# A change to a kernel

A Trainium2 kernel in raw Bass. Each change is traced through the code before it is run; then its result is given, and at the end why.

## The inputs

From the reference program:

~~~python
kernel_name = 'mk_decoder_preln_d1_seqx_r8_14d6cb'
~~~

The reference program's inputs, by name, type and shape:

~~~text
x: float32 [8, 128, 256]
ctx_2048: float32 [8, 128, 256]
L0_attn_W_dq: float32 [256, 128]
L0_attn_W_uq: float32 [128, 224]
L0_attn_W_qr: float32 [128, 32]
L0_attn_W_dkv: float32 [256, 170]
L0_attn_W_ukv: float32 [170, 480]
L0_attn_W_kr: float32 [256, 32]
L0_attn_W_o: float32 [256, 256]
L0_attn_q_ln_w: float32 [128]
L0_attn_q_ln_b: float32 [128]
L0_attn_kv_ln_w: float32 [170]
L0_attn_kv_ln_b: float32 [170]
L0_xattn_Wh: float32 [2, 128, 128]
L0_xattn_wg_w: float32 [256, 256]
L0_xattn_wo_w: float32 [256, 256]
L0_xattn_gn_gamma: float32 [256]
L0_xattn_gn_beta: float32 [256]
L0_ffn_gate_w: float32 [16, 256]
L0_ffn_w_gate_up: float32 [16, 256, 352]
L0_ffn_w_down: float32 [16, 176, 256]
L0_ffn_shared_gate_up: float32 [256, 704]
L0_ffn_shared_down: float32 [352, 256]
~~~

## The kernel

This version passes the check below. Parts that the changes do not touch are left out, as marked.

~~~python
import numpy as np
import concourse.bass as bass
from concourse import mybir
from contextlib import ExitStack
T = 128
B = 8
D = 256
KD = D // 128
H, DH = 16, 16
HN = 14
NOPE = HN * DH
ROPE = (H - HN) * DH
QP = D // 2
KP = 2 * D // 3
KPH = KP // 2
MW = QP + KP + 2 * ROPE
QW = D + ROPE
CH = 4
NC = H // CH
HD = 128
XH = D // HD
E = 16
I = 176
IH = I // 2
SI = 2 * I
SLOTS = 2 * B * T
# ... lines 27 to 32 stand in the diff
EARLY = 6
C_ID, C_ROPE, C_HEAD, C_DECAY = 0, 128, 128 + 4 * DH, 128 + 4 * DH + 8
C_IOTA = C_DECAY + XH * T
C_N = C_IOTA + E
R_THR, R_LOW, R_BLK, R_SLOT, R_TOK, R_DUMMY = (int(v) for v in np.cumsum([0, B, E * E, BLOCKS, T, 2 * B]))
R_N = R_DUMMY + BLOCKS
def constants():
# ... lines 40 to 42 left out
    freqs = (1.0 / 10000.0 ** (np.arange(0, DH, 2, dtype=np.float32) / DH)).astype(np.float32)
    ang = p.astype(np.float32)[:, None] * freqs[None, :]
    cos, sin = np.cos(ang), np.sin(ang)
    c[:, C_ROPE:C_ROPE + 4 * DH] = np.concatenate([cos, cos, cos, cos, -sin, sin, -sin, sin], 1)
    c[:, C_HEAD:C_HEAD + 8] = p[:, None] // DH == np.arange(8)[None, :]
# ... lines 48 to 54 left out
def routing_constants():
# ... lines 56 to 58 left out
    c[:, R_LOW:R_LOW + E * E] = (np.arange(E)[None, :] < np.arange(E)[:, None]).reshape(1, -1)
# ... lines 60 to 65 left out
def bf16_constants():
    p = np.arange(128)
    c = np.concatenate([np.where(p[None, :] <= p[:, None], 0.0, MASKED), p[:, None] < p[None, :]], 1)
    return c.astype(mybir.dt.np(mybir.dt.bfloat16))
def decoder_layer(nc, x, ctx_in, table, table_b, table_r, w_m, w_q, w_kv, w_out, ln_q, ln_kv, wh, wg, wo, gn,
# ... lines 71 to 74 left out
    with ctx:
        def sb(name, shape, dt=f32):
            return ctx.enter_context(nc.sbuf_tensor(name, shape, dt))
        def sem(name):
            return ctx.enter_context(nc.semaphore(name))
# ... lines 80 to 82 left out
        wm_s = sb("wm_s", [128, KD, MW])
        idf = tab[:, C_ID:C_ID + 128]
# ... lines 85 to 90 left out
        wkv_s = sb("wkv_s", [KPH, 2, NOPE + D])
# ... lines 92 to 106 left out
        cv_s = sb("cv_s", [128, B, XH, HD])
        kbd = sb("kbd", [128, 2, 2, 8, T])
        xh = sb("xh", [128, 2, D])
        xT = sb("xT", [128, 2, KD, T])
        lat = sb("lat", [128, 2, QP + KP])
# ... lines 112 to 130 stand in the diff
        ve = sb("ve", [128, 2, 2, 1])
        rs = sb("rs", [128, 2, 2, 1])
        agp = sb("agp", [128, 2, 2, 2, 2])
        vep = sb("vep", [128, 2, 2, 2])
        rsp = sb("rsp", [128, 2, 2, 2])
# ... lines 136 to 140 left out
        bank = [ctx.enter_context(nc.psum_tensor(f"bank{i}", [128, 512], f32)) for i in range(8)]
        NX = 3
        XPARTS = [(0, 1), (1, 3), (3, 8)]
        ld_x = [sem(f"ld_x{i}") for i in range(NX)]
        (ld_table, ld_table_b, ld_w_m, ld_w_q, ld_w_kv, ld_ln, ld_w_out, ld_ctx0, ld_ctx1, ld_wh,
         ld_wg_wo, ld_gate, ld_shared, ld_gate_up, ld_down) = [sem(n) for n in (
            "ld_table ld_table_b ld_w_m ld_w_q ld_w_kv ld_ln ld_w_out ld_ctx0 ld_ctx1 ld_wh ld_wg_wo ld_gate "
            "ld_shared ld_gate_up ld_down").split()]
        ld_table_r, ld_identity = sem("ld_table_r"), sem("ld_identity")
# ... lines 150 to 171 stand in the diff
            "dve_decayed pe_mix dve_mix_var pool_mix_rstd dve_mix_normed pe_mix_T act_mix_T pool_gated "
            "pe_cross_out dve_x2_var pool_x2_rstd dve_ffn_in pe_ffn_in_T act_ffn_in_T pe_logits").split()]
        act_x2, pe_shared_up = sem("act_x2"), sem("pe_shared_up")
        (dve_logits, act_router_exp, dve_top2, pe_counts, dve_block_experts) = [sem(n) for n in (
            "dve_logits act_router_exp dve_top2 pe_counts dve_block_experts").split()]
        dve_slot_hot, pe_slot_table, dve_rows, dma_ffn_in = [sem(n) for n in "dve_slot_hot pe_slot_table dve_rows dma_ffn_in".split()]
        (pe_shared_gate, act_shared_silu, dve_shared_hidden, pe_shared_T, act_shared_T, pe_shared_down,
         dve_shared_added) = [sem(n) for n in (
            "pe_shared_gate act_shared_silu dve_shared_hidden pe_shared_T act_shared_T pe_shared_down "
            "dve_shared_added").split()]
        dma_gathered = [sem(f"dma_gathered{i}") for i in range(RB)]
        dma_scattered = [sem(f"dma_scattered{i}") for i in range(RB)]
        (pe_block_T, dve_block_T, pe_expert_up, act_expert_silu, dve_hidden, pe_hidden_T, act_hidden_T,
         pe_expert_down, dve_expert_out) = [sem(n) for n in (
            "pe_block_T dve_block_T pe_expert_up act_expert_silu dve_hidden pe_hidden_T act_hidden_T "
            "pe_expert_down dve_expert_out").split()]
        dma_token_outputs = [sem(f"dma_token_outputs{i}") for i in range(B)]
        dve_first_sum, dve_second_sum, dma_out = sem("dve_first_sum"), sem("dve_second_sum"), sem("dma_out")
# ... lines 190 to 195 left out
        ptr = [prT[:].rearrange("p r h t -> p (r h t)"), 0]
        qtr = [qkT[:].rearrange("p r h t -> p (r h t)"), 0]
        qkr = [qk[:].rearrange("p r t -> p (r t)"), 0]
# ... lines 199 to 201 left out
        yT = [xT, bxT]
        zT = [oT, prr[0][:, 0:KD * 2 * T].rearrange("p (k b t) -> p k b t", k=KD, b=2)]
# ... lines 204 to 234 left out
        yg = [half.rearrange("p (r k d) -> p r k d", r=B // 2, k=2) for half in
# ... lines 236 to 246 left out
        def _(sp):
# ... lines 248 to 258 left out
            sp.dma_start(wkv_s[:], w_kv.rearrange("(k p) n -> p k n", p=KPH)).then_inc(ld_w_kv, 16)
# ... lines 260 to 263 left out
            sp.dma_start(wout_s[:], w_out.rearrange("(k p) n -> p k n", p=128)).then_inc(ld_w_out, 16)
# ... lines 265 to 279 left out
            sp.wait_ge(pe_scores, NC * B)
# ... lines 281 to 287 left out
                sp.wait_ge(dma_scattered[r], 16 * len(range(r, BLOCKS, RB)))
            for t in range(B):
                sp.dma_start(yg[t],
                             expert_out[0:SLOTS, :].rearrange("(k b p) d -> b p k d", k=2, b=B)[t]).then_inc(dma_token_outputs[t], 16)
            sp.wait_ge(dma_out, 16 * B)
# ... lines 293 to 299 stand in the diff
                nc.gpsimd.tensor_tensor(rs[:, kind, b % 2, :], ve[:, kind, b % 2, :], halfpow[:, 0:1],
                                        ALU.pow).then_inc(done, 1)
            def rsqrt_latent(b):
                pool.wait_ge(dve_latents_var, b + 1)
                nc.gpsimd.tensor_tensor(rs2[:, b % 2, :], ve2[:, b % 2, :], halfpow[:], ALU.pow).then_inc(pool_latents_rstd, 1)
            def expand(b, g):
                pool.wait_ge(act_qk_T, b + 1)
                if b >= 2:
                    pool.wait_ge(pe_scores, NC * (b - 2) + 2 * (g + 1))
                nc.gpsimd.tensor_tensor(
# ... lines 310 to 319 stand in the diff
                    rsqrt_latent(i + 2)
                if tiles(i + 1):
                    expand(i + 1, 0)
                if 0 < i + 3 < B:
                    rsqrt(LX, i + 3, dve_x_var, pool_x_rstd)
                if tiles(i + 1):
                    expand(i + 1, 1)
            def rsqrt_pair(kind, q, ready, done):
                pool.wait_ge(ready, q + 1)
                nc.gpsimd.tensor_tensor(rsp[:, kind, q % 2, :], vep[:, kind, q % 2, :], halfpow[:], ALU.pow).then_inc(done, 1)
            def gate_mix(q):
# ... lines 331 to 334 left out
                nc.gpsimd.tensor_tensor(zT[q % 2][:], qx_s[:, 2 * q:2 * q + 2, 0:KD, :].rearrange("p b k t -> p k b t"),
                                        yT[q % 2][:], ALU.mult).then_inc(pool_gated, 1)
# ... lines 337 to 349 left out
            for f in range(2):
                last = nc.gpsimd.tensor_tensor(
                    num_b[:, f].rearrange("p (k t) b -> p k t b", k=2), num.rearrange("p (k t) b -> p k t b", k=2),
                    tabr[:, R_TOK + f * B:R_TOK + (f + 1) * B].unsqueeze(1).unsqueeze(3).to_broadcast([128, 2, B, BLOCKS]),
                    ALU.mult)
# ... lines 355 to 370 left out
        def _(pe):
            mm, tr = nc.tensor.matmul, nc.tensor.transpose
            def front_transpose(b):
                pe.wait_ge(dve_x_normed, b + 1)
                if b >= 5:
                    pe.wait_ge(act_cross_queries, b - 4)
                for k in range(KD):
                    last = tr(bank[5][:, k * T:(k + 1) * T], xh[:, b % 2, k * 128:(k + 1) * 128], idf)
                last.then_inc(pe_x_T, 1)
            def front_project(b):
                pe.wait_ge(act_x_T, b + 1)
                if b >= 1:
                    pe.wait_ge(dve_queries, b)
                for k in range(KD):
                    last = mm(bank[4][:, 0:MW], xT[:, b % 2, k, :], wm_s[:, k, :], start=k == 0, stop=k == KD - 1)
                last.then_inc(pe_latents, 1)
            def latent_transpose(b):
                pe.wait_ge(dve_latents_normed, b + 1)
                tr(bank[4][:, 0:T], lat[:, b % 2, 0:QP], idf)
                for k in range(2):
                    last = tr(bank[4][0:KPH, (k + 1) * T:(k + 2) * T],
                              lat[:, b % 2, QP + k * KPH:QP + (k + 1) * KPH], idf)
# ... lines 393 to 400 stand in the diff
                mm(bank[4][:, 0:QW], cqT[:, b % 2, :], wq_s[:], start=True, stop=True).then_inc(pe_queries, 1)
            def qk_transpose(b):
                pe.wait_ge(dve_queries, b + 1)
                pe.wait_ge(act_keys_values, b + 1)
                pe.wait_ge(act_x_T, min(b + 2, B))
                for k in range(4):
                    last = tr(bank[5][:, k * T:(k + 1) * T], qk[:, b % 2, k * 128:(k + 1) * 128], idf)
                last.then_inc(pe_qk_T, 1)
            def scores(n):
                b, c = n // NC, n % NC
                g = c // 2
                if c == 0:
                    pe.wait_ge(act_qk_T, b + 1)
                if c % 2 == 0:
                    pe.wait_ge(pool_keys_spread, 2 * b + g + 1)
                if n >= 2:
                    pe.wait_ge(dve_masked, n - 1)
                h0 = (c % 2) * CH
                o = bank[n % 2][:].rearrange("p (h k) -> p h k", h=CH)
                mm(o, qkT[:, b % 2, g, :], kbd[:, b % 2, g, h0:h0 + CH, :], start=True, stop=True).then_inc(pe_scores, 1)
            def prob_transpose(n):
                pe.wait_ge(act_exp, n + 1)
                if n >= 1:
                    pe.wait_ge(act_probs_T, n)
                for h in range(CH):
                    last = tr(bank[2][:, h * T:(h + 1) * T], pr_s[:, n % 2, h, :], idf)
                last.then_inc(pe_probs_T, 1)
            def weigh_values(n):
                b, c = n // NC, n % NC
# ... lines 430 to 454 stand in the diff
            def cross_transpose(b):
                pe.wait_ge(dve_x1_normed, b + 1)
                for k in range(KD):
                    last = tr(out_bank(b)[:, k * T:(k + 1) * T], xb[:, b % 2, k * 128:(k + 1) * 128], idf)
                last.then_inc(pe_x1_T, 1)
            def cross_queries(b):
                pe.wait_ge(act_x1_T, b + 1)
                pe.wait_ge(act_qk_T, min(b + 4, B))
                if b == B - 1:
                    pe.wait_ge(dve_masked, NC * B)
                for h in range(XH):
                    last = mm(bank[5 if b < B - 1 else 1][:, h * T:(h + 1) * T], wh_s[:, h, :], qx_s[:, b, XH + h, :],
                              start=True, stop=True)
                last.then_inc(pe_cross_queries, 1)
            def cross_scores(b):
                pe.wait_ge(act_cross_queries, b + 1)
                for h in range(XH):
                    last = mm(bank[7][:, h * T:(h + 1) * T], ck_s[:, h, b, :], qx_s[:, b, h, :],
                              start=b == 0 and h == 0, stop=b == B - 1, skip_group_check=True)
                last.then_inc(pe_cross_scores, 1)
            def ctx_part(g, step):
                if step == 0:
                    pe.wait_ge((ld_ctx0, ld_ctx1)[g], 16)
                    for h in range(XH):
                        for j in range(4):
                            last = tr(bank[6 + h][:, j * T:(j + 1) * T], cs[:, 4 * g + j, h * HD:(h + 1) * HD], idf)
                        last.then_inc(pe_ctx_T, 1)
                if step == 1:
                    pe.wait_ge(ld_wh, 16)
                    for h in range(XH):
# ... lines 485 to 487 left out
                        mm(bank[h][:], wh_s[:, h, :], cT[:, h, :, :], start=True, stop=True).then_inc(pe_ctx_keys, 1)
                if step == 2:
                    pe.wait_ge(act_ctx_keys, XH * (g + 1))
                    for j in range(4):
                        for h in range(XH):
                            last = mm(bank[1 + j // 2][:, (j % 2) * D + h * HD:(j % 2) * D + (h + 1) * HD],
# ... lines 494 to 496 left out
            def gates(q, m):
                if q < 2 and m == 0:
                    pe.wait_ge(act_gates, 1) if q else pe.wait_ge(dve_queries, B)
                if q == 3 and m == 0:
                    pe.wait_ge(act_cross_queries, B - 1)
                for k in range(KD):
                    last = mm(bank[gate_bank[q]][:, 2 * m * T:2 * (m + 1) * T], wg_s[:, k, m * 128:(m + 1) * 128],
# ... lines 504 to 506 left out
            def cross_residual(q):
                if q == 0:
                    pe.wait_ge(act_x1_T, B - 1)
                if q >= 2:
                    pe.wait_ge(act_x2, q - 1)
                mm(bank[cross_bank[q % 2]][:], idf, x1_s[:, 2 * q:2 * q + 2, :].rearrange("p b d -> p (b d)"),
                   start=True, stop=False, skip_group_check=True)
            tiles = lambda b: 0 <= b < B
            def attention(n):
                if 0 <= n < NC * B:
                    scores(n)
                if 0 <= n - 2 < NC * B:
                    prob_transpose(n - 2)
                if 0 <= n - 3 < NC * B:
# ... lines 521 to 541 left out
            for i in range(B):
# ... lines 543 to 545 left out
                attention(NC * i)
                if tiles(i + 1):
                    keys_values(i + 1)
                if tiles(i + 2):
                    front_transpose(i + 2)
                if i == 0:
                    pe.wait_ge(act_ctx_values, 4)
                attention(NC * i + 1)
                if tiles(i - 2):
                    out_project(i - 2)
# ... lines 556 to 561 stand in the diff
                    cross_transpose(i - 2)
                if tiles(i - 3):
                    cross_scores(i - 3)
                if i == B - 2:
                    gates(0, 0)
                attention(NC * i + 3)
                if i == B - 2:
# ... lines 569 to 576 stand in the diff
                    cross_queries(i - 2)
            out_project(B - 2)
# ... lines 579 to 588 stand in the diff
            gates(2, 0)
            gates(2, 1)
            cross_transpose(B - 1)
            cross_queries(B - 1)
            gates(3, 0)
            cross_scores(B - 1)
            cross_residual(0)
            def cross_mix(q):
                pe.wait_ge(dve_decayed, 1)
                o = bank[mix_bank[q]][:].rearrange("p (b h e) -> p b h e", b=2, h=XH)
                for h in range(XH):
                    last = mm(o[:, :, h, :], aT[:, h, :], cv_s[:, 2 * q:2 * q + 2, h, :],
                              start=h == 0, stop=h == XH - 1, skip_group_check=True)
                last.then_inc(pe_mix, 1)
            def mix_transpose(q):
                pe.wait_ge(dve_mix_normed, q + 1)
                pe.wait_ge(act_mix_T, q) if q else pe.wait_ge(act_gates, 3)
                for b in range(2):
                    for k in range(KD):
                        last = tr(bank[2][:, (2 * k + b) * T:(2 * k + b + 1) * T],
                                  yh[q % 2][:, b, k * 128:(k + 1) * 128], idf)
                last.then_inc(pe_mix_T, 1)
            def cross_out(q):
                pe.wait_ge(pool_gated, q + 1)
                for b in range(2):
                    for k in range(KD):
                        last = mm(bank[cross_bank[q % 2]][:, b * D:(b + 1) * D], zT[q % 2][:, k, b, :], wo_s[:, k, :],
                                  start=False, stop=b == 1 and k == KD - 1, skip_group_check=True)
                last.then_inc(pe_cross_out, 1)
            def ffn_transpose(q):
# ... lines 619 to 621 left out
                for b in range(2):
                    for k in range(KD):
                        last = tr(bank[4][:, (2 * k + b) * T:(2 * k + b + 1) * T],
                                  x1_s[:, 2 * q + b, k * 128:(k + 1) * 128], idf)
                last.then_inc(pe_ffn_in_T, 1)
            def router(q):
                pe.wait_ge(act_ffn_in_T, q + 1)
                for b in (2 * q, 2 * q + 1):
                    for k in range(KD):
                        last = mm(bank[5][:, b * E:(b + 1) * E], xfT[:, k, b, :], gate_s[:, k, :],
                                  start=k == 0, stop=k == KD - 1)
                last.then_inc(pe_logits, 1)
            def shared_gate(b):
                pe.wait_ge(act_ffn_in_T, b // 2 + 1)
                pe.wait_ge(dve_shared_hidden, b - 1) if b >= 2 else pe.wait_ge(act_x2, (b + 1) * PAIRS // 2)
                for k in range(KD):
                    last = mm(bank[shared_bank[b % 2][0]][:, 0:SI], xfT[:, k, b, :], sgu_s[:, k, 0:SI],
                              start=k == 0, stop=k == KD - 1)
                last.then_inc(pe_shared_gate, 1)
            def shared_up(b):
                for k in range(KD):
                    last = mm(bank[shared_bank[b % 2][1]][:, 0:SI], xfT[:, k, b, :], sgu_s[:, k, SI:2 * SI],
                              start=k == 0, stop=k == KD - 1)
                last.then_inc(pe_shared_up, 1)
            def shared_transpose(b):
                pe.wait_ge(dve_shared_hidden, b + 1)
                pe.wait_ge(act_shared_T, b) if b else pe.wait_ge(act_ffn_in_T, PAIRS)
                for k in range(3):
                    r = min(128, SI - k * 128)
                    last = tr(bank[4][0:r, k * T:(k + 1) * T], sh[:, b % 2, k * 128:k * 128 + r], idf)
                last.then_inc(pe_shared_T, 1)
            def shared_down(b):
# ... lines 654 to 656 left out
                for k in range(3):
                    r = min(128, SI - k * 128)
                    last = mm(bank[0][:, 0:D], shT[0:r, b % 2, k, :], sdn_s[0:r, k, :], start=k == 0, stop=k == 2)
                last.then_inc(pe_shared_down, 1)
            def count_pairs():
# ... lines 662 to 664 left out
                for t in range(B - 1):
                    mm(rank[:, (t + 1) * E:].rearrange("p (t e) -> p t e", e=E), onesb[:],
                       mb[:, t:t + 1, :].to_broadcast([128, B - 1 - t, E]), start=t == 0, stop=False,
                       skip_group_check=True)
                mm(rank, trib, mb[:].rearrange("p t e -> p (t e)"), start=False, stop=True, skip_group_check=True)
# ... lines 670 to 714 left out
            def step(i, j, nth):
                par = j % 2
# ... lines 717 to 796 left out
                shared_down(b)
        @block.scalar
        def _(act):
            copy = lambda o, i: nc.scalar.activation(o, i, ACT.Copy)
            def exps(n):
# ... lines 802 to 810 stand in the diff
                if b >= 2:
                    act.wait_ge(pe_qk_T, b - 1)
# ... lines 813 to 824 stand in the diff
                    act.wait_ge(pe_latents, b - 1)
                copy(xT[:, b % 2, :, :].rearrange("p k t -> p (k t)"), bank[5][:, 0:D]).then_inc(act_x_T, 1)
            def qkT_out(b):
                act.wait_ge(pe_qk_T, b + 1)
                if b >= 2:
                    act.wait_ge(pe_scores, NC * (b - 1))
                    act.wait_ge(pool_keys_spread, 2 * (b - 1))
                copy(qkT[:, b % 2, :, :].rearrange("p k t -> p (k t)"), bank[5][:, 0:4 * T]).then_inc(act_qk_T, 1)
            def prT_out(n):
                act.wait_ge(pe_probs_T, n + 1)
                if n >= 2:
                    act.wait_ge(pe_weighed, n - 1)
                copy(prT[:, n % 2, :, :].rearrange("p k t -> p (k t)"), bank[2][:]).then_inc(act_probs_T, 1)
            def x1T_out(b):
                act.wait_ge(pe_x1_T, b + 1)
                copy(qx_s[:, b, XH:XH + KD, :].rearrange("p k t -> p (k t)"),
                     bank[3 if b < B - 1 else 0][:, 0:D]).then_inc(act_x1_T, 1)
            def queries_out(b):
                act.wait_ge(pe_cross_queries, b + 1)
                copy(qx_s[:, b, 0:XH, :].rearrange("p k t -> p (k t)"),
                     bank[5 if b < B - 1 else 1][:, 0:XH * T]).then_inc(act_cross_queries, 1)
            def gates_out(q):
                act.wait_ge(pe_gates, q + 1)
                act.wait_ge(pe_cross_scores, 2 * (q + 1))
                nc.scalar.activation(qx_s[:, 2 * q:2 * q + 2, 0:KD, :], bank[gate_bank[q]][:].rearrange("p (k b t) -> p b k t", k=KD, b=2),
                                     ACT.Relu).then_inc(act_gates, 1)
            def latents_out(b):
# ... lines 852 to 854 left out
                nc.scalar.activation(cqT[:, b % 2, :], bank[4][:, 0:T], ACT.Identity, scale=lnq_s[:, 0:1], bias=lnq_s[:, 1:2])
                for k in range(2):
                    last = nc.scalar.activation(ckvT[:, b % 2, k, :], bank[4][0:KPH, (k + 1) * T:(k + 2) * T],
                                                ACT.Identity, scale=lnkv_s[:, k, 0:1], bias=lnkv_s[:, k, 1:2])
                last.then_inc(act_latents, 1)
            def ctx_out(g, step):
                if step == 0:
                    for h in range(XH):
# ... lines 863 to 865 left out
                        copy(cT[:, h, :, :].rearrange("p j t -> p (j t)"), bank[6 + h][:]).then_inc(act_ctx_T, 1)
                if step == 1:
                    for h in range(XH):
                        act.wait_ge(pe_ctx_keys, XH * g + h + 1)
                        copy(ck_s[:, h, 4 * g:4 * g + 4, :].rearrange("p j t -> p (j t)"), bank[h][:]).then_inc(act_ctx_keys, 1)
                if step == 2:
                    for j in range(2):
                        act.wait_ge(pe_ctx_values, 2 * g + j + 1)
                        copy(cv_s[:, 4 * g + 2 * j:4 * g + 2 * j + 2, :, :].rearrange("p j h t -> p (j h t)"),
                             bank[1 + j][:]).then_inc(act_ctx_values, 1)
            tiles = lambda b: 0 <= b < B
            def attention(n):
                if 0 <= n - 2 < NC * B:
                    prT_out(n - 2)
                if 0 <= n < NC * B:
# ... lines 881 to 894 left out
            for i in range(B):
                attention(NC * i)
                if tiles(i + 1):
                    kv_out(i + 1)
                if tiles(i + 2):
# ... lines 900 to 913 stand in the diff
                if i == B - 2:
                    gates_out(0)
                if tiles(i - 2):
                    queries_out(i - 2)
            attention(NC * B)
# ... lines 919 to 925 stand in the diff
            queries_out(B - 1)
            gates_out(3)
            def yT_out(q):
                act.wait_ge(pe_mix_T, q + 1)
                if q >= 2:
                    act.wait_ge(pool_gated, q - 1)
                for k in range(KD):
                    last = nc.scalar.activation(yT[q % 2][:, k, :, :].rearrange("p b t -> p (b t)"),
                                                bank[2][:, 2 * k * T:2 * (k + 1) * T],
                                                ACT.Identity, scale=gn_s[:, k, 0:1], bias=gn_s[:, k, 1:2])
                last.then_inc(act_mix_T, 1)
            def xfT_out(q):
                act.wait_ge(pe_ffn_in_T, q + 1)
                copy(xfT[:, :, 2 * q:2 * q + 2, :], bank[4][:].rearrange("p (k b t) -> p k b t", k=KD, b=2)).then_inc(act_ffn_in_T, 1)
            def x2_out(q):
                act.wait_ge(pe_cross_out, q + 1)
                copy(x_s[:, 2 * q:2 * q + 2, :].rearrange("p b d -> p (b d)"), bank[cross_bank[q % 2]][:]).then_inc(act_x2, 1)
# ... lines 943 to 947 left out
            def shT_out(b):
# ... lines 949 to 951 left out
                copy(shT[:, b % 2, 0:2, :].rearrange("p k t -> p (k t)"), bank[4][:, 0:2 * T])
                copy(shT[0:SI - 256, b % 2, 2, :], bank[4][0:SI - 256, 2 * T:3 * T]).then_inc(act_shared_T, 1)
# ... lines 954 to 975 left out
            def silu(i, par, first=False):
# ... lines 977 to 979 left out
                nc.scalar.activation(bs[:, par, :], bank[2 + par][:, 0:I], ACT.Silu).then_inc(act_expert_silu, 1)
            def hT_out(i, par, first=False):
# ... lines 982 to 984 left out
                copy(bhT[:, par, :, :].rearrange("p k t -> p (k t)"), bank[1][0:IH, 0:2 * T]).then_inc(act_hidden_T, 1)
# ... lines 986 to 1005 left out
        def _(dve):
            V = nc.vector
            count = [0]
            def link(ins):
                count[0] += 1
                ins.then_inc(chain, 1)
                dve.wait_ge(chain, count[0])
            def variance(kind, b, src, eps, done):
                link(V.bn_stats(st[:, 0, :], src))
                link(V.bn_aggr(ag[:, kind, b % 2, :], st[:, 0, :]))
                V.tensor_scalar_add(ve[:, kind, b % 2, :], ag[:, kind, b % 2, 1:2], eps).then_inc(done, 1)
            def normalize(kind, b, o, src):
                return V.tensor_scalar(o, src, ag[:, kind, b % 2, 0:1], rs[:, kind, b % 2, :], ALU.subtract, ALU.mult)
# ... lines 1019 to 1021 left out
            def x_normalize(b):
                dve.wait_ge(pool_x_rstd, b + 1)
# ... lines 1024 to 1026 left out
            def mask_max(n):
                s = bank[n % 2][:].rearrange("p (h k) -> p h k", h=CH)
                dve.wait_ge(pe_scores, n + 1)
                if n >= 2:
                    dve.wait_ge(act_exp, n - 1)
                V.scalar_tensor_tensor(sc_s[:, n % 2, :, :], s, DH ** -0.5, maskb.unsqueeze(1).to_broadcast([128, CH, T]),
# ... lines 1033 to 1040 stand in the diff
                dve.wait_ge(pe_queries, b + 1)
# ... lines 1042 to 1048 stand in the diff
                link(V.bn_stats(st[:, 1, :], bank[4][:, QP:QP + KP]))
                V.bn_aggr(ag2[:, b % 2, 0, :], st[:, 0, :])
                link(V.bn_aggr(ag2[:, b % 2, 1, :], st[:, 1, :]))
                V.tensor_scalar_add(ve2[:, b % 2, :], ag2[:, b % 2, :, 1], LN_EPS).then_inc(dve_latents_var, 1)
            def latent_normalize(b):
                if b >= 2:
                    dve.wait_ge(pe_latents_T, b - 1)
                    dve.wait_ge(pe_qk_T, b - 1)
                dve.wait_ge(pool_latents_rstd, b + 1)
# ... lines 1058 to 1072 stand in the diff
                dve.wait_ge(dve_x1, b + 1)
                variance(LX1, b, x1_s[:, b, :], LN_EPS, dve_x1_var)
            def x1_normalize(b):
                dve.wait_ge(pool_x1_rstd, b + 1)
                if b >= 2:
                    dve.wait_ge(pe_x1_T, b - 1)
                normalize(LX1, b, xb[:, b % 2, :], x1_s[:, b, :]).then_inc(dve_x1_normed, 1)
# ... lines 1080 to 1084 left out
            tiles = lambda b: 0 <= b < B
            def chunk(n):
                if 0 <= n < NC * B:
                    mask_max(n)
            for i in range(-2, B):
# ... lines 1090 to 1095 stand in the diff
                if tiles(i - 2):
                    residual_attention(i - 2)
                    x1_normalize(i - 2)
                chunk(NC * i + 2)
                if tiles(i + 2):
                    latent_variance(i + 2)
                if tiles(i - 1):
                    out_normalize(i - 1)
                if tiles(i + 2):
                    latent_normalize(i + 2)
                chunk(NC * i + 3)
                if 0 < i + 3 < B:
# ... lines 1108 to 1113 stand in the diff
            dve.wait_ge(pe_cross_scores, B)
            link(V.tensor_tensor(atmp, bank[7][:, 0:XH * T].rearrange("p (h t) -> p h t", h=XH),
                                 tab[:, C_DECAY:C_DECAY + XH * T].rearrange("p (h t) -> p h t", h=XH), ALU.mult))
            link(V.scalar_tensor_tensor(aT, atmp, -1.0, atmp, ALU.mult, ALU.max))
            V.tensor_scalar_max(aT, aT, 1.0).then_inc(dve_decayed, 1)
            def variance_pair(kind, q, src, eps, done):
                V.bn_stats(st[:, 0, :], src[:, 0, :])
                link(V.bn_stats(st[:, 1, :], src[:, 1, :]))
                V.bn_aggr(agp[:, kind, q % 2, 0, :], st[:, 0, :])
                link(V.bn_aggr(agp[:, kind, q % 2, 1, :], st[:, 1, :]))
                V.tensor_scalar_add(vep[:, kind, q % 2, :], agp[:, kind, q % 2, :, 1], eps).then_inc(done, 1)
            def normalize_pair(kind, q, o, src):
                for b in range(2):
                    last = V.tensor_scalar(o[:, b, :], src[:, b, :], agp[:, kind, q % 2, b, 0:1],
                                           rsp[:, kind, q % 2, b:b + 1], ALU.subtract, ALU.mult)
# ... lines 1129 to 1148 left out
            def shared_mul(b):
# ... lines 1150 to 1153 left out
                V.tensor_tensor(sh[:, b % 2, :], bank[shared_bank[b % 2][1]][:, 0:SI], sg[:, b % 2, :],
                                ALU.mult).then_inc(dve_shared_hidden, 1)
# ... lines 1156 to 1174 left out
            iota = tab[:, C_IOTA:C_IOTA + E].unsqueeze(1).to_broadcast([128, B, E])
            wide = lambda s: s.unsqueeze(2).to_broadcast([128, B, E])
# ... lines 1177 to 1180 left out
            link(V.reduce_max(s8[:, 4, :], logits, AX.X))
            V.tensor_tensor(lg, logits, wide(s8[:, 4, :]), ALU.subtract).then_inc(dve_logits, 1)
            dve.wait_ge(act_router_exp, 1)
            link(V.reduce_sum(s8[:, 5, :], ex, AX.X))
            link(V.reciprocal(s8[:, 6, :], s8[:, 5, :]))
            link(V.tensor_tensor(prob, ex, wide(s8[:, 6, :]), ALU.mult))
            def best(k):
                link(V.reduce_max(top_w[k], prob, AX.X))
                link(V.tensor_tensor(t128[:, 0], prob, wide(top_w[k]), ALU.is_lt))
                link(V.scalar_tensor_tensor(t128[:, 1], t128[:, 0], float(E), iota, ALU.mult, ALU.add))
                link(V.tensor_reduce(top_i[k], t128[:, 1], op=ALU.min, axis=AX.X))
                link(V.tensor_tensor(oh[:, k], iota, wide(top_i[k]), ALU.is_equal))
# ... lines 1193 to 1216 left out
            link(V.tensor_single_scalar(posi[:, 2, :], posi[:, 0, :], T.bit_length() - 1, op=ALU.logical_shift_right))
            link(V.tensor_copy(posf[:, 1:3, :], posi[:, 1:3, :]))
            shared_mul(3)
            shared_add(2)
            V.tensor_tensor(num, tabr[:, R_BLK:R_BLK + BLOCKS].unsqueeze(1).to_broadcast([128, 2 * B, BLOCKS]),
                                 posf[:, 2, :].unsqueeze(2).to_broadcast([128, 2 * B, BLOCKS]), ALU.is_equal).then_inc(dve_block_hot, 1)
            V.tensor_tensor(hot, tabr[:, R_SLOT:R_SLOT + T].unsqueeze(1).to_broadcast([128, 2 * B, T]),
                            posf[:, 1, :].unsqueeze(2).to_broadcast([128, 2 * B, T]), ALU.is_equal).then_inc(dve_slot_hot, 1)
            shared_mul(4)
            shared_add(3)
            link(V.tensor_tensor(bcmp, nb[0:1, 1, :].unsqueeze(1).to_broadcast([1, BLOCKS, E]),
                                 tabr[0:1, R_BLK:R_BLK + BLOCKS].unsqueeze(2).to_broadcast([1, BLOCKS, E]), ALU.is_le))
            link(V.reduce_sum(be[:, 0, :], bcmp, AX.X))
# ... lines 1230 to 1232 left out
            link(V.tensor_copy(ids[:, 0, :], second_n))
            link(V.tensor_tensor(ids[:, 1, :], best_n, ids[:, 0, :], ALU.add))
            link(V.tensor_scalar(ids[:, 2, :], ids[:, 0, :], 0.0, float(B * T), ALU.is_gt, ALU.mult))
            V.tensor_scalar(idx[:, 0, :], ids[:, 1, :], -1.0, 0.0, ALU.add, ALU.max)
            link(V.scalar_tensor_tensor(ids[:, 3, :], ids[:, 1, :], 0.0, tabr[:, R_DUMMY:R_DUMMY + BLOCKS],
                                        ALU.is_equal, ALU.mult))
            link(V.tensor_tensor(ids[:, 3, :], ids[:, 3, :], ids[:, 2, :], ALU.add))
# ... lines 1240 to 1243 left out
            def bT_out(i, par, first=False):
# ... lines 1245 to 1247 left out
                V.tensor_copy(bxT[:, par, :, :].rearrange("p k t -> p (k t)"), bank[6 + par][:, 0:D]).then_inc(dve_block_T, 1)
            def h_mul(i, par, first=False):
# ... lines 1250 to 1252 left out
                V.tensor_tensor(bh[:, par, :], bank[2 + par][:, I:2 * I], bs[:, par, :], ALU.mult).then_inc(dve_hidden, 1)
            def y_out(i, par, slot, nth):
# ... lines 1255 to 1257 left out
                V.tensor_copy(by[:, slot, :], bank[4 + par][:, 0:D]).then_inc(dve_expert_out, 1)
# ... lines 1259 to 1282 left out
            for t in range(0, B, 2):
# ... lines 1284 to 1288 left out
                for k in range(2):
                    for u in (t, t + 1):
                        dve.wait_ge(dve_first_sum, u + 1) if k else dve.wait_ge(dma_token_outputs[u], 16)
                        V.scalar_tensor_tensor(x_s[:, u, :], yg[u][:, k, :], top_w[k][:, u:u + 1], x_s[:, u, :],
                                               ALU.mult, ALU.add).then_inc(dve_second_sum if k else dve_first_sum, 1)
def kernel(**inputs):
    import numpy as _np
    import concourse.bacc as _bacc
# ... lines 1297 to 1302 stand in the diff
    arrays = {
        "x": g["x"],
        "ctx_in": g["ctx_2048"],
        "table": constants(),
        "table_b": bf16_constants(),
# ... lines 1308 to 1315 stand in the diff
        "wg": g["L0_xattn_wg_w"],
        "wo": g["L0_xattn_wo_w"],
        "gn": _np.stack([g["L0_xattn_gn_gamma"], g["L0_xattn_gn_beta"]], 1),
        "gate": g["L0_ffn_gate_w"].T,
# ... lines 1320 to 1326 left out
    for name, v in arrays.items():
        v = _np.ascontiguousarray(v)
        feed[f"in_{name}"] = v
        args.append(nc.dram_tensor(f"in_{name}", v.shape, _mybir.dt.from_np(v.dtype), kind="ExternalInput").ap())
# ... lines 1331 to 1334 left out
~~~

## The check

Each version is built for the chip and then run in the instruction-level simulator with its race detector on. The run must end, and the outputs must be finite and agree with the reference within bounds. A version can fail by a data race, a semaphore race, a deadlock, NaN or inf, wrong values, a read of memory that it has not written, or a refusal by the build. The simulator fills memory that was never written with NaN and refuses most reads of bytes that still belong to an earlier tile.

## Change 1, to the kernel above

~~~diff
--- before.py
+++ after.py
@@ -27,6 +27,7 @@
 BLOCKS = (SLOTS + E * (T - 1)) // T
 LN_EPS, GN_EPS = 1e-5, 1e-3
 MASKED = -1e30
+VB = 8 * 2 * DH + DH
 DUMMY = SLOTS
 RB = 4
 PAIRS = B // 2
@@ -112,19 +113,21 @@
         cqT = sb("cqT", [128, 2, T])
         ckvT = sb("ckvT", [KPH, 2, 2, T])
         qk = sb("qk", [128, 2, 2 * D])
-        rope_t = sb("rope_t", [128, 2, 2, 2 * ROPE])
-        v_s = sb("v_s", [128, 3, H, DH + 1])
+        rope_t = sb("rope_t", [128, 2, 2 * ROPE])
+        v_s = sb("v_s", [128, 3, 2, VB])
         qkT = sb("qkT", [128, 2, 4, T])
         mx = sb("mx", [128, 2, CH])
         sc_s = sb("sc_s", [128, 2, CH, T])
         pr_s = sb("pr_s", [128, 2, CH, T])
         prT = sb("prT", [128, 2, CH, T])
         rden = sb("rden", [128, 2, H])
-        o_s = sb("o_s", [128, 2, D])
+        den = sb("den", [128, 2, H])
         oT = sb("oT", [128, 2, KD, T])
         xb = sb("xb", [128, 2, D])
         bxT = sb("bxT", [128, 2, KD, T])
         cs = qx_s[:].rearrange("p b k t -> p (b k t)")[:, 0:B * D].rearrange("p (b d) -> p b d", b=B)
+        rdx = bxT[:, 1].rearrange("p k t -> p (k t)")
+        rdT = bxT[:, 0].rearrange("p k t -> p (k t)")
         cT = pr_s[:].rearrange("p r h t -> p (r h t)").rearrange("p (h j t) -> p h j t", h=XH, j=4)
         st = sb("st", [128, 2, 6])
         ag = sb("ag", [128, 2, 2, 2])
@@ -150,22 +153,22 @@
         dve_block_hot, pool_block_numbers = sem("dve_block_hot"), sem("pool_block_numbers")
         set_ones, set_pool = sem("set_ones"), sem("set_pool")
         (pe_x_T, pe_latents, pe_latents_T, pe_keys_values, pe_queries, pe_qk_T, pe_scores, pe_probs_T,
-         pe_weighed, pe_attn_T, pe_attn_out, pe_x1_T, pe_cross_queries, pe_cross_scores) = [sem(n) for n in (
+         pe_weighed, pe_rden_T, pe_attn_out, pe_x1_T, pe_cross_queries, pe_cross_scores) = [sem(n) for n in (
             "pe_x_T pe_latents pe_latents_T pe_keys_values pe_queries pe_qk_T pe_scores pe_probs_T pe_weighed "
-            "pe_attn_T pe_attn_out pe_x1_T pe_cross_queries pe_cross_scores").split()]
+            "pe_rden_T pe_attn_out pe_x1_T pe_cross_queries pe_cross_scores").split()]
         pe_gates, act_gates = sem("pe_gates"), sem("act_gates")
         pe_ctx_T, pe_ctx_keys, pe_ctx_values = sem("pe_ctx_T"), sem("pe_ctx_keys"), sem("pe_ctx_values")
         chain = sem("chain")
         (dve_x_var, dve_x_normed, dve_queries, dve_masked, dve_row_max, dve_x1, dve_x1_var,
-         dve_x1_normed, dve_latents_var, dve_latents_normed, dve_attn_normed) = [sem(n) for n in (
+         dve_x1_normed, dve_latents_var, dve_latents_normed, dve_attn_normed, dve_rden) = [sem(n) for n in (
             "dve_x_var dve_x_normed dve_queries dve_masked dve_row_max dve_x1 dve_x1_var dve_x1_normed "
-            "dve_latents_var dve_latents_normed dve_attn_normed").split()]
-        (act_exp, act_keys_values, act_attn_T, act_x_T, act_qk_T, act_probs_T, act_x1_T,
+            "dve_latents_var dve_latents_normed dve_attn_normed dve_rden").split()]
+        (act_exp, act_keys_values, act_rden_T, act_x_T, act_qk_T, act_probs_T, act_x1_T,
          act_cross_queries, act_latents, act_ctx_T, act_ctx_keys, act_ctx_values) = [sem(n) for n in (
-            "act_exp act_keys_values act_attn_T act_x_T act_qk_T act_probs_T act_x1_T act_cross_queries "
+            "act_exp act_keys_values act_rden_T act_x_T act_qk_T act_probs_T act_x1_T act_cross_queries "
             "act_latents act_ctx_T act_ctx_keys act_ctx_values").split()]
-        (pool_x_rstd, pool_latents_rstd, pool_x1_rstd, pool_keys_spread) = [sem(n) for n in (
-            "pool_x_rstd pool_latents_rstd pool_x1_rstd pool_keys_spread").split()]
+        (pool_x_rstd, pool_latents_rstd, pool_x1_rstd, pool_keys_spread, pool_rden_spread) = [sem(n) for n in (
+            "pool_x_rstd pool_latents_rstd pool_x1_rstd pool_keys_spread pool_rden_spread").split()]
         (dve_decayed, pe_mix, dve_mix_var, pool_mix_rstd, dve_mix_normed, pe_mix_T, act_mix_T,
          pool_gated, pe_cross_out, dve_x2_var, pool_x2_rstd, dve_ffn_in, pe_ffn_in_T, act_ffn_in_T,
          pe_logits) = [sem(n) for n in (
@@ -293,7 +296,7 @@
         @block.gpsimd
         def _(pool):
             nc.gpsimd.memset(halfpow[:], -0.5).then_inc(set_pool, 1)
-            nc.gpsimd.memset(v_s[:, :, :, DH:DH + 1], 1.0).then_inc(set_pool, 1)
+            nc.gpsimd.memset(v_s[:], 0.0).then_inc(set_pool, 1)
             pool.wait_ge(set_pool, 2)
             def rsqrt(kind, b, ready, done):
                 pool.wait_ge(ready, b + 1)
@@ -310,10 +313,18 @@
                     kbd[:, b % 2, g, :, :],
                     qkT[:, b % 2, 2 + g, :].unsqueeze(1).to_broadcast([128, 8, T]),
                     tab[:, C_HEAD:C_HEAD + 8].unsqueeze(2).to_broadcast([128, 8, T]), ALU.mult).then_inc(pool_keys_spread, 1)
+            def spread_rden(b):
+                pool.wait_ge(dve_rden, b + 1)
+                if b >= 1:
+                    pool.wait_ge(pe_rden_T, b)
+                nc.gpsimd.tensor_copy(rdx.rearrange("p (h d) -> p h d", h=H),
+                                      rden[:, b % 2, :].unsqueeze(2).to_broadcast([128, H, DH])).then_inc(pool_rden_spread, 1)
             rsqrt(LX, 0, dve_x_var, pool_x_rstd)
             pool.wait_ge(ld_table, 16)
             tiles = lambda b: 0 <= b < B
             for i in range(-2, B + 2):
+                if tiles(i - 1):
+                    spread_rden(i - 1)
                 if tiles(i - 2):
                     rsqrt(LX1, i - 2, dve_x1_var, pool_x1_rstd)
                 if tiles(i + 2):
@@ -393,8 +404,8 @@
                 last.then_inc(pe_latents_T, 1)
             def keys_values(b):
                 pe.wait_ge(act_latents, b + 1)
-                if b >= 3:
-                    pe.wait_ge(act_attn_T, b - 2)
+                if b >= 4:
+                    pe.wait_ge(act_x1_T, b - 3)
                 for k in range(2):
                     last = mm(bank[3][:, 0:NOPE + D], ckvT[:, b % 2, k, :], wkv_s[:, k, :], start=k == 0, stop=k == 1)
                 last.then_inc(pe_keys_values, 1)
@@ -430,25 +441,29 @@
                 pe.wait_ge(act_probs_T, n + 1)
                 if c == 0 and b >= 1:
                     pe.wait_ge(dve_attn_normed, b)
+                half, par = c // 2, c % 2
                 for h in range(CH):
-                    hh = c * CH + h
-                    last = mm(bank[6][:, hh * (DH + 1):(hh + 1) * (DH + 1)], prT[:, n % 2, h, :],
-                              v_s[:, b % 3, hh, :], start=True, stop=True)
+                    v0 = (4 * half + h) * 2 * DH
+                    v0 = VB - DH + v0 if par else v0
+                    last = mm(bank[6][2 * DH * h:2 * DH * (h + 1), half * T:(half + 1) * T],
+                              v_s[:, b % 3].rearrange("p a n -> p (a n)")[:, v0:v0 + 2 * DH], prT[:, n % 2, h, :],
+                              start=c == 0, stop=c == NC - 1, skip_group_check=True)
                 last.then_inc(pe_weighed, 1)
             def out_bank(b):
                 return bank[3] if b < B - 1 else bank[0]
-            def out_transpose(b):
+            def rden_transpose(b):
+                pe.wait_ge(pool_rden_spread, b + 1)
+                for k in range(KD):
+                    last = tr(bank[6][:, (KD + k) * T:(KD + k + 1) * T],
+                              rdx[:, k * T:(k + 1) * T], idf)
+                last.then_inc(pe_rden_T, 1)
+            def out_project(b):
                 pe.wait_ge(dve_attn_normed, b + 1)
+                pe.wait_ge(act_keys_values, min(b + 4, B))
                 if 1 <= b < B - 1:
                     pe.wait_ge(act_x1_T, b)
                 if b == B - 1:
                     pe.wait_ge(dve_masked, NC * B)
-                for k in range(KD):
-                    last = tr(out_bank(b)[:, k * T:(k + 1) * T], o_s[:, b % 2, k * 128:(k + 1) * 128], idf)
-                last.then_inc(pe_attn_T, 1)
-            def out_project(b):
-                pe.wait_ge(act_attn_T, b + 1)
-                pe.wait_ge(act_keys_values, min(b + 4, B))
                 for k in range(KD):
                     last = mm(out_bank(b)[:, 0:D], oT[:, b % 2, k, :], wout_s[:, k, :], start=k == 0, stop=k == KD - 1)
                 last.then_inc(pe_attn_out, 1)
@@ -556,6 +571,8 @@
                 if tiles(i + 2):
                     front_project(i + 2)
                 attention(NC * i + 2)
+                if tiles(i - 1):
+                    rden_transpose(i - 1)
                 if tiles(i + 1):
                     qk_transpose(i + 1)
                 if tiles(i - 2):
@@ -569,8 +586,6 @@
                     gates(0, 1)
                 if i == B - 1:
                     gates(1, 0)
-                if tiles(i - 1):
-                    out_transpose(i - 1)
                 if tiles(i + 2):
                     latent_transpose(i + 2)
                 if tiles(i - 2):
@@ -579,10 +594,10 @@
             attention(NC * B)
             attention(NC * B + 1)
             attention(NC * B + 2)
+            rden_transpose(B - 1)
             cross_scores(B - 3)
             cross_transpose(B - 2)
             gates(1, 1)
-            out_transpose(B - 1)
             cross_queries(B - 2)
             out_project(B - 1)
             cross_scores(B - 2)
@@ -802,9 +817,12 @@
                 act.wait_ge(dve_row_max, n + 1)
                 if n >= 2:
                     act.wait_ge(pe_probs_T, n - 1)
+                if n >= 2 * NC and n % NC == 0:
+                    act.wait_ge(dve_rden, n // NC - 1)
                 for h in range(CH):
+                    d0 = n % NC // 2 * 8 + 2 * h + n % 2
                     last = nc.scalar.activation(pr_s[:, n % 2, h, :], sc_s[:, n % 2, h, :], ACT.Exp,
-                                                bias=mx[:, n % 2, h:h + 1])
+                                                bias=mx[:, n % 2, h:h + 1], accum_out=den[:, n // NC % 2, d0:d0 + 1])
                 last.then_inc(act_exp, 1)
             def kv_out(b):
                 act.wait_ge(pe_keys_values, b + 1)
@@ -813,12 +831,13 @@
                 if b >= 3:
                     act.wait_ge(pe_weighed, NC * (b - 2))
                 copy(qk[:, b % 2, D:D + NOPE], bank[3][:, 0:NOPE])
-                copy(v_s[:, b % 3, :, 0:DH], bank[3][:, NOPE:NOPE + D].rearrange("p (h d) -> p h d", h=H)).then_inc(act_keys_values, 1)
-            def ot_out(b):
-                act.wait_ge(pe_attn_T, b + 1)
-                if b >= 2:
-                    act.wait_ge(pe_attn_out, b - 1)
-                copy(oT[:, b % 2, :, :].rearrange("p k t -> p (k t)"), bank[3 if b < B - 1 else 0][:, 0:D]).then_inc(act_attn_T, 1)
+                copy(v_s[:, b % 3, :, 0:VB - DH].rearrange("p a (h e) -> p a h e", h=8)[:, :, :, 0:DH],
+                     bank[3][:, NOPE:NOPE + D].rearrange("p (a h d) -> p a h d", a=2, h=8)).then_inc(act_keys_values, 1)
+            def rdT_out(b):
+                act.wait_ge(pe_rden_T, b + 1)
+                if b >= 1:
+                    act.wait_ge(dve_attn_normed, b)
+                copy(rdT, bank[6][:, KD * T:2 * KD * T]).then_inc(act_rden_T, 1)
             def xT_out(b):
                 act.wait_ge(pe_x_T, b + 1)
                 if b >= 2:
@@ -900,14 +919,14 @@
                     xT_out(i + 2)
                 attention(NC * i + 1)
                 attention(NC * i + 2)
+                if tiles(i - 1):
+                    rdT_out(i - 1)
                 if tiles(i + 1):
                     qkT_out(i + 1)
                 if tiles(i - 2):
                     x1T_out(i - 2)
                 if i >= 0:
                     prT_out(NC * i + 1)
-                if tiles(i - 1):
-                    ot_out(i - 1)
                 if tiles(i + 2):
                     latents_out(i + 2)
                 exps(NC * i + 3)
@@ -919,7 +938,7 @@
             attention(NC * B + 1)
             x1T_out(B - 2)
             gates_out(1)
-            ot_out(B - 1)
+            rdT_out(B - 1)
             queries_out(B - 2)
             gates_out(2)
             x1T_out(B - 1)
@@ -1033,8 +1052,8 @@
                                        ALU.mult, ALU.add).then_inc(dve_masked, 1)
                 dve.wait_ge(dve_masked, n + 1)
                 V.tensor_reduce(mx[:, n % 2, :], sc_s[:, n % 2, :, :], op=ALU.max, axis=AX.X, negate=True).then_inc(dve_row_max, 1)
-            def rope(par, which, src, dst, done):
-                t = rope_t[:, par, which, :]
+            def rope(which, src, dst, done):
+                t = rope_t[:, which, :]
                 link(V.tensor_tensor(t, src, tab[:, C_ROPE:C_ROPE + 2 * ROPE], ALU.mult))
                 V.tensor_tensor(dst, t[:, 0:ROPE], t[:, ROPE:2 * ROPE], ALU.add).then_inc(done, 1)
             def q_out(b):
@@ -1042,7 +1061,7 @@
                 if b >= 2:
                     dve.wait_ge(pe_qk_T, b - 1)
                 link(V.tensor_copy(qk[:, b % 2, 0:NOPE], bank[4][:, 0:NOPE]))
-                rope(b % 2, 0, bank[4][:, NOPE:NOPE + 2 * ROPE], qk[:, b % 2, NOPE:D], dve_queries)
+                rope(0, bank[4][:, NOPE:NOPE + 2 * ROPE], qk[:, b % 2, NOPE:D], dve_queries)
             def latent_variance(b):
                 dve.wait_ge(pe_latents, b + 1)
                 V.bn_stats(st[:, 0, :], bank[4][:, 0:QP])
@@ -1058,15 +1077,18 @@
                 for j, (lo, hi) in enumerate(((0, QP), (QP, QP + KP))):
                     V.tensor_scalar(lat[:, b % 2, lo:hi], bank[4][:, lo:hi], ag2[:, b % 2, j, 0:1],
                                     rs2[:, b % 2, j:j + 1], ALU.subtract, ALU.mult)
-                rope(b % 2, 1, bank[4][:, QP + KP:MW], qk[:, b % 2, D + NOPE:2 * D], dve_latents_normed)
+                rope(1, bank[4][:, QP + KP:MW], qk[:, b % 2, D + NOPE:2 * D], dve_latents_normed)
+            def denominators(b):
+                dve.wait_ge(act_exp, NC * (b + 1))
+                if b >= 2:
+                    dve.wait_ge(pool_rden_spread, b - 1)
+                V.reciprocal(rden[:, b % 2, :], den[:, b % 2, :]).then_inc(dve_rden, 1)
             def out_normalize(b):
-                o = bank[6][:, 0:H * (DH + 1)].rearrange("p (h d) -> p h d", h=H)
                 dve.wait_ge(pe_weighed, NC * (b + 1))
-                link(V.reciprocal(rden[:, b % 2, :], o[:, :, DH]))
+                dve.wait_ge(act_rden_T, b + 1)
                 if b >= 2:
-                    dve.wait_ge(pe_attn_T, b - 1)
-                V.tensor_tensor(o_s[:, b % 2, :].rearrange("p (h d) -> p h d", h=H), o[:, :, 0:DH],
-                                rden[:, b % 2, :].unsqueeze(2).to_broadcast([128, H, DH]), ALU.mult).then_inc(dve_attn_normed, 1)
+                    dve.wait_ge(pe_attn_out, b - 1)
+                V.tensor_tensor(oT[:, b % 2, :, :].rearrange("p k t -> p (k t)"), bank[6][:, 0:D], rdT, ALU.mult).then_inc(dve_attn_normed, 1)
             def residual_attention(b):
                 dve.wait_ge(pe_attn_out, b + 1)
                 V.tensor_tensor(x1_s[:, b, :], bank[3 if b < B - 1 else 0][:, 0:D], x_s[:, b, :], ALU.add).then_inc(dve_x1, 1)
@@ -1090,6 +1112,8 @@
                 chunk(NC * i)
                 if 0 < i + 2 < B:
                     x_normalize(i + 2)
+                if tiles(i - 1):
+                    denominators(i - 1)
                 if tiles(i + 1):
                     q_out(i + 1)
                 chunk(NC * i + 1)
@@ -1108,6 +1132,7 @@
                     x_variance(i + 3)
             residual_attention(B - 2)
             x1_normalize(B - 2)
+            denominators(B - 1)
             out_normalize(B - 1)
             residual_attention(B - 1)
             x1_normalize(B - 1)
@@ -1297,6 +1322,9 @@
     from concourse import mybir as _mybir
     from concourse.bass_utils import run_bass_kernel_spmd as _run
     g = {k: _np.asarray(v) for k, v in inputs.items()}
+    def by_quadrant(w):
+        lead = w.shape[0]
+        return w.reshape(lead, 2, 2, CH, DH)
     def swapped(w):
         return w.reshape(w.shape[0], -1, 2, DH // 2)[:, :, ::-1, :].reshape(w.shape)
     a = "L0_attn_"
@@ -1308,8 +1336,9 @@
         "table_r": routing_constants(),
         "w_m": _np.concatenate([g[a + "W_dq"], g[a + "W_dkv"], g[a + "W_kr"], swapped(g[a + "W_kr"])], 1),
         "w_q": _np.concatenate([g[a + "W_uq"], g[a + "W_qr"], swapped(g[a + "W_qr"])], 1),
-        "w_kv": g[a + "W_ukv"],
-        "w_out": g[a + "W_o"].T,
+        "w_kv": _np.concatenate([g[a + "W_ukv"][:, :NOPE],
+                                 by_quadrant(g[a + "W_ukv"][:, NOPE:]).transpose(0, 2, 1, 3, 4).reshape(KP, D)], 1),
+        "w_out": by_quadrant(g[a + "W_o"]).transpose(1, 3, 2, 4, 0).reshape(D, D),
         "ln_q": _np.stack([g[a + "q_ln_w"], g[a + "q_ln_b"]], 1),
         "ln_kv": _np.stack([g[a + "kv_ln_w"], g[a + "kv_ln_b"]], 1),
         "wh": g["L0_xattn_Wh"],
~~~

### Trace

1. Hunks in the diff's order.
- `VB = 8 * 2 * DH + DH` = 272.
- SBUF: `rope_t` loses its parity axis; `v_s` becomes `[128, 3, 2, VB]`; `o_s` goes, `den` comes; `rdx`/`rdT` are views of `bxT[:, 1]`/`bxT[:, 0]`.
- Semaphores: `pe_attn_T`, `act_attn_T` go; `pe_rden_T`, `act_rden_T`, `dve_rden`, `pool_rden_spread` come.
- Pool: `v_s` is zeroed whole; `spread_rden(i - 1)` leads each trip.
- PE: `keys_values` wait; `weigh_values` writes bank 6 transposed; `rden_transpose` uses bank 6 columns 256:512; `out_project` takes over waits; call sites move.
- ACT: `accum_out` into `den`; `kv_out` destination; `rdT_out` replaces `ot_out`.
- DVE: `rope`, `denominators`, `out_normalize`, and their calls.
- Host: `w_kv`, `w_out` columns and rows are permuted.

2. V windows. Even chunks use `v0 = (4 * half + h) * 32`, giving 16 values then 16 zeros. Odd chunks use 256 + 32k in the flat 544 columns; the second block starts at 272, so the window is 16 zeros then 16 values. The largest window is 256 + 224 + 32 = 512, inside 544. `kv_out` fills only columns `0:DH` of each 32, so the memset zeros last. The first `kv_out` follows `rsqrt_latent`, which Pool issues after `pool.wait_ge(set_pool, 2)`. The windows are correct and initialised.

3. Does `start=c == 0` suit bank 6? Each h writes one 32-partition quadrant. Chunk 0 clears that quadrant's bits over the bank and writes columns 0:128; chunk 1 adds there; chunk 2 finds clear bits at 128:256 and overwrites; chunk 3 adds. The Trainium skill's PSUM page states this clearing by bank and quadrant. `rden_transpose` in the same bank could clear bits mid-group. Trip i issues it after `attention(NC*i + 2)`, whose weighing is n = 4i - 1, the last chunk of b = i - 1; the next group begins in `attention(NC*i + 3)`. It falls between groups, so no sum is lost.

4. Bank 6 collisions. `rdT_out` reads after `pe_rden_T`; `out_normalize` reads after `pe_weighed` and `act_rden_T`; the next chunk 0 waits `dve_attn_normed`. PE, ACT and DVE are therefore serial there.

5. Layout. `d0 = n % NC // 2 * 8 + 2 * h + n % 2` orders heads as half, h, parity. Spread by 16 and transposed, row 32h + 16·parity + d of half k receives that head's reciprocal, matching step 2. `by_quadrant(W_o).transpose(1, 3, 2, 4, 0)` gives the same row order, and `w_kv` gives parity, half, h, d, matching `(a h d)`. The values agree.

6. Bank 3. In trip i PE runs `keys_values(i+1)`, `out_project(i-2)`, `cross_transpose(i-2)`. The overwrite by b = i + 1 needs `x1T_out(i-3)`, which is count b - 3; the printed wait is that. For b = 4 in trip 3, count 1 is `x1T_out(0)` in trip 2. `out_project(b)` waits `act_keys_values` of b + 4, the copy of keys_values(b+3). Both close.

7. Reuse of `den`, `rden`, `rdx`, `oT`. `exps` of n = 8 waits `dve_rden` 1, so `den` slot 0 has been read. `denominators(2)` waits `pool_rden_spread` 1. `spread_rden(1)` waits `pe_rden_T` 1. `out_normalize(2)` waits `pe_attn_out` 1. All four close. Pool touches SBUF only, and the DVE multiply has one PSUM input.

8. Does the new Pool head-of-trip wait fit DVE's order? First trip: i = 1, Pool waits `dve_rden` 1. DVE trip 1 issues `chunk(4)`, `x_normalize(3)`, then `denominators(0)`. `x_normalize(3)` needs `pool_x_rstd` 4, from `rsqrt(LX, 3, ...)` at Pool trip 0. No block.

9. Middle: i = 4. Pool waits `dve_rden` 4, then `rsqrt(LX1, 2, dve_x1_var, pool_x1_rstd)` gives count 3. DVE trip 4 issues `denominators(3)` before `residual_attention(2)` and `x1_normalize(2)`. Pool passes the spread first, then serves x1. No block. Trip 7 has the same order: `denominators(6)` precedes `x1_normalize(5)`, served by `rsqrt(LX1, 5)` as count 6.

10. Last: i = 8 on Pool. `tiles(7)` holds, so `spread_rden(7)` comes first: `pool.wait_ge(dve_rden, b + 1)` needs 8. Only afterwards does `rsqrt(LX1, 6, dve_x1_var, pool_x1_rstd)` raise `pool_x1_rstd` to 7.

DVE's loop ends at i = 7, leaving `dve_rden` at 7. Its tail reads `residual_attention(B - 2)`, `x1_normalize(B - 2)`, `denominators(B - 1)`. `x1_normalize(6)` begins with `dve.wait_ge(pool_x1_rstd, b + 1)`, that is 7.

Pool holds at `dve_rden` 8 with `pool_x1_rstd` at 6. DVE holds at `pool_x1_rstd` 7 with `dve_rden` at 7. Each increment sits behind the other engine's wait.

11. Could another producer break the cycle? In the printed code `dve_rden` is raised only by the reciprocal in `denominators`, and `pool_x1_rstd` only by this `rsqrt` call. Both instruction sequences are printed in full around the point. An engine's own instruction stream does not pass a blocked wait, per the Trainium skill's architecture page: each engine has its own program counter and synchronises by semaphores. The cycle is independent of timing.

12. Remaining tail. PE's `rden_transpose(7)` waits `pool_rden_spread` 8 and so stops too; `cross_transpose(6)` behind it also needs `dve_x1_normed` 7. ACT's `x1T_out(6)` waits on that. No engine offers an escape.

13. `rope_t` with one slot. `link` orders the multiply and add. The next `q_out` waits `pe_queries`, and PE's `front_project` ahead of the `keys_values` that raises it waits `dve_queries`, so the earlier add is complete. The `which=1` slot is guarded likewise through `latent_transpose` and `dve_latents_normed`. No earlier race appears.

14. Weighing. Layout, banks and waits close up to b = 6; no earlier data race, wrong index or illegal operand was found. The certain fault is the Pool/DVE cycle at the last batch: Pool asks for the eighth denominators before serving the seventh x1 rstd, while DVE asks for them in the opposite order. The forecast is a hang at the end of the attention stage.

Verdict before the run: it deadlocks (chance of passing: 3 in 100).

### Result

The version deadlocked.

~~~text
DeadlockException: Deadlock detected!
simulate(): machine quiescent with 30 timeline(s) still parked — deadlock:
  Core 0: DVE waits for PL, PL waits for DVE.
  The program has branches, so an instruction said to be still to come may never run.
  Core 0: DVE is stuck at I-3179 (EventSemaphore, just before kernel.py:1037): pool_x1_rstd (Sem170) is 6 and must be >= 7. PL I-228 (TensorTensor, kernel.py:303) would add 1,
~~~

## Trying a fix

Steps 10 and 11 found it: DVE is parked in x1_normalize(6) with pool_x1_rstd (Sem170) at 6 against 7, while Pool's add at I-228 sits behind spread_rden(7), which needs dve_rden 8. The message breaks off after "would add 1,". The DVE tail must raise dve_rden before x1_normalize(B - 2), as its loop does.

~~~diff
--- before.py
+++ after.py
@@ -1131,7 +1131,7 @@
                 if 0 < i + 3 < B:
                     x_variance(i + 3)
+            denominators(B - 1)
             residual_attention(B - 2)
             x1_normalize(B - 2)
-            denominators(B - 1)
             out_normalize(B - 1)
             residual_attention(B - 1)
~~~

denominators(7) needs act_exp 32 and pool_rden_spread 6. The last exps follow chunk(31) and need nothing from x1_normalize(6), so dve_rden reaches 8, Pool spreads and then raises pool_x1_rstd to 7. PE and ACT tails keep their order and find each count. No buffer or count changes. What remains is a fault hidden behind the hang, in the left-out uses of bxT or in numerics of the new layout; the printed waits make that unlikely. Chance of passing: 87 in 100.

The patched version passed the check.

The run confirms that the patched version ends and passes in the simulator; it was not run on a chip. The patch cures the fault, since both engines now take the two handshakes in the same order, and it adds no wait. It gives up no part of the change; DVE only waits for the last exponentials before the seventh residual. Serving the rsqrt before `spread_rden` in Pool's last trips would be another place, which no run tested.

## Why change 1 failed

The deciding rule comes from the code: two engines deadlock when each increment sits behind the other engine's wait, whatever the timing. In the starting kernel Pool had no `spread_rden`, so no wait on DVE's denominators preceded the rsqrt in that trip. A chip would hang too (not run): the Trainium skill's page on debugging hangs lists unsatisfiable semaphore waits as a cause.

The trace in hindsight. The forecast was right, and step 10 decided it. The message prints the values of `pool_x1_rstd`; those of `dve_rden` follow from the code. Step 11 rests its blocked-wait claim on an inference: the architecture page says that engines have their own streams and synchronise through semaphores, and the message confirms the stop. The patched version passing settles, for the simulator, the doubts in steps 2 to 7 and 13 about windows, bank 6, bank 3 and buffer reuse, since those lines are unchanged there.

To carry over. When a change adds a cross-engine handshake to a pipelined loop, compare the order of the two engines' waits and increments in the hand-written tail as well as in a middle trip.
